# A change to a kernel

A Trainium2 kernel in raw Bass. Each change is traced through the code before it is run; then its result is given, and at the end why.

## The inputs

From the reference program:

~~~python
kernel_name = 'mk_sandwich_d1_jaxref_r4_ce00f2'
~~~

The reference program's inputs, by name, type and shape:

~~~text
L0_attn_x: float32 [8, 1024, 256]
L0_attn_norm_w: float32 [256]
L0_attn_in_proj_w: float32 [3080, 256]
L0_attn_conv_w: float32 [2560, 4]
L0_attn_conv_b: float32 [2560]
L0_attn_dt_bias: float32 [8]
L0_attn_A_log: float32 [8]
L0_attn_D_skip: float32 [8]
L0_attn_gnorm_w: float32 [512]
L0_attn_out_proj_w: float32 [256, 512]
L0_ffn_W_up: float32 [1024, 256]
L0_ffn_W_down: float32 [256, 1024]
L0_ffn_W_q: float32 [512, 256]
L0_ffn_keys: float32 [4, 64, 2, 64]
L0_ffn_down_embed: float32 [1024, 256]
L0_ffn_up_embed: float32 [1024, 256]
~~~

## The kernel

This version passes the check below. Parts that the changes do not touch are left out, as marked.

~~~python
from contextlib import ExitStack
import concourse.bass as bass
from concourse import mybir
P = 128
ALU = mybir.AluOpType
ACT = mybir.ActivationFunctionType
BF16 = mybir.dt.bfloat16
F32 = mybir.dt.float32
U32 = mybir.dt.uint32
AX_X = mybir.AxisListType.X
D = 256
DK = D // P
HEADS = 8
HD = 64
G = 128
INNER = HEADS * HD
XBC = INNER + 2 * HEADS * G
PROJ = INNER + XBC + HEADS
TAPS = 4
CHUNK = 128
CH = 2
# ... lines 22 to 24 left out
XP, BP = INNER // TOK, HEADS // 2
# ... lines 26 to 39 left out
    def __init__(self, sem, per=1):
        self.sem, self.per = sem, per
    def at(self, group, k=0):
        return group * self.per + k + 1
def later(group):
    return not (isinstance(group, int) and group == 0)
# ... lines 46 to 48 left out
    def one(self):
        self.n += 1
        return 1
    def restart(self):
        self.n = 0
def sandwich(nc, x, in_wT, norm_w, conv_w, conv_b, dt_bias, A_log, D_skip, gnorm_w, out_wT,
# ... lines 55 to 59 left out
    with ExitStack() as ctx:
        def sb(name, shape, dt=F32):
            return ctx.enter_context(nc.sbuf_tensor(name, shape, dt))
        def sem(name):
            return ctx.enter_context(nc.semaphore(name))
        def sig(name, per=1):
            return Sig(sem(name), per)
# ... lines 67 to 77 left out
        head_c = sb("head_c", [P, 3, HEADS])
        neg_a = sb("neg_a", [P, HEADS])
        tri = sb("tri", [P, P])
        ones = sb("ones", [P, P])
        ident = sb("ident", [P, P])
        ident_b = sb("ident_b", [P, P], BF16)
        zero_b = sb("zero_b", [P, P], BF16)
        mask_b = sb("mask_b", [P, 4, P], BF16)
        keep_tab = sb("keep_tab", [P, 2, NG])
        half_neg = sb("half_neg", [P, 2 * CH])
        x_in = sb("x_in", [P, CH, D])
        x_res = sb("x_res", [P, CH, D])
        u = sb("u", [P, CH, D])
        hn = sb("hn", [P, CH, D])
        hT = sb("hT", [P, DK, TOK])
        halo_sum = sb("halo_sum", [P, TILES, TAPS - 1])
        halo_part = sb("halo_part", [P, TILES, TAPS - 2])
        acc = sb("acc", [P, 2, 2, TOK])
        halo = sb("halo", [P, TILES, TAPS - 1])
        xbcT = sb("xbcT", [P, TILES, TOK])
        keep = sb("keep", [P, 2])
        dtp = sb("dtp", [P, CH, HEADS])
        dt0 = sb("dt0", [P, CH, HEADS])
        dt1 = sb("dt1", [P, CH, HEADS])
        dt2 = sb("dt2", [P, CH, HEADS])
        dte = sb("dte", [P, CH, HEADS])
        dte2 = sb("dte2", [P, CH, HEADS])
# ... lines 105 to 111 stand in the diff
        lnst = sb("lnst", [P, CH, 6])
        mv1 = sb("mv1", [P, CH, 2])
        mv2 = sb("mv2", [P, CH, 2])
        mv3 = sb("mv3", [P, CH, 2])
        rs12 = sb("rs12", [P, 2 * CH])
        shift12 = sb("shift12", [P, 2 * CH])
        neg_mean = sb("neg_mean", [P, CH])
        neg_mean4 = sb("neg_mean4", [P, CH])
        shift4 = sb("shift4", [P, CH])
        ve = sb("ve", [P, 2 * CH])
        ve3 = sb("ve3", [P, CH])
        ve4 = sb("ve4", [P, CH])
        vey = sb("vey", [P, CH])
        sumst = sb("sumst", [P, CH, 6])
        resst = sb("resst", [P, CH, 6])
        rsy = sb("rsy", [P, CH])
        rs3 = sb("rs3", [P, CH])
        rs4 = sb("rs4", [P, CH])
        Xt = sb("Xt", [P, INNER])
        Xdt = sb("Xdt", [P, INNER])
        Xw = sb("Xw", [P, INNER])
        DX = sb("DX", [P, INNER])
        Btok = sb("Btok", [P, HEADS, G])
        Ldec = sb("Ldec", [P, HEADS, CHUNK])
        sL = sb("sL", [P, HEADS, CHUNK])
# ... lines 137 to 162 left out
        Em = sb("Em", [P, CH * RH, XD, KEYS])
        W = sb("W", [P, EXPERTS])
        WT = sb("WT", [P, ET, P])
        f = sb("f", [P, CH, D])
        fst = sb("fst", [P, CH, 6])
        mvf = sb("mvf", [P, CH, 2])
        vf = sb("vf", [P, CH])
        rsf = sb("rsf", [P, CH])
        banks = [ctx.enter_context(nc.psum_tensor(f"bank{i}", [P, 512], F32)) for i in range(6)]
        ring, pairb, yb, f0 = banks[0:2], banks[2:4], banks[4], banks[5]
        fA = ctx.enter_context(nc.psum_tensor("products", [P, EXPERTS], F32))
        loaded_c = sem("loaded_c")
        loaded_in, loaded_out, loaded_w = sem("loaded_in"), sem("loaded_out"), sem("loaded_w")
        consts = sem("consts")
        folded = sem("folded")
        simw_ps, simw_sb = sem("simw_ps"), sem("simw_sb")
        x_loaded, xres_loaded = sem("x_loaded"), sem("xres_loaded")
        x_read = sig("x_read")
        stored = sem("stored")
        own_dve, own_act, own_pool = sem("own_dve"), sem("own_act"), sem("own_pool")
        arrived_dve, arrived_act, arrived_pool = sem("arrived_dve"), sem("arrived_act"), sem("arrived_pool")
# ... lines 184 to 189 stand in the diff
        conv_done, silu_done = sig("conv_done", TILES), sig("silu_done", PAIRS)
        rows_ps, decay_done = sig("rows_ps", 2 * CH), sig("decay_done", 2 * CH)
        X_ps, X_sb, z_ps, z_done = sig("X_ps", CH), sig("X_sb", CH), sig("z_ps", CH), sig("z_done", CH)
        Bt_ps, Bt_sb = sig("Bt_ps", 2 * CH), sig("Bt_sb", 2 * CH)
        sc_ps, sL_done = sig("sc_ps", 2 * CH), sig("sL_done", 2 * CH)
        Yi_ps, Yi_read = sig("Yi_ps", CH), sig("Yi_read", CH)
        Xdt_done, Xw_done, DX_done = sig("Xdt_done", CH), sig("Xw_done", CH), sig("DX_done", CH)
        S_ps, H_scaled, H_done, H_kept = sig("S_ps", CH), sig("H_scaled", CH), sig("H_done", CH), sig("H_kept")
        bounds_done = sig("bounds_done")
        Yn_ps, Yn_read = sig("Yn_ps", CH), sig("Yn_read", CH)
        y_done, sq_done = sig("y_done", CH), sig("sq_done", CH)
        yT_ps, yT_sb = sig("yT_ps", CH), sig("yT_sb", CH)
        rooty, out_ps, out_read = sig("rooty"), sig("out_ps", CH), sig("out_read")
        stats3, root3, stats4, root4 = sig("stats3"), sig("root3"), sig("stats4"), sig("root4")
        h2_done, h2T_ps, h2T_sb, xres_read = sig("h2_done"), sig("h2T_ps"), sig("h2T_sb"), sig("xres_read")
        sim_ps, sim_sb = sig("sim_ps", CH), sig("sim_sb", CH)
        A_ps = sig("A_ps", CH)
        up_ps, up_done = sig("up_ps", FT // 2), sig("up_done", FT // 2)
        earg_done, ee_done, rden_done = sig("earg_done", CH), sig("ee_done"), sig("rden_done")
        E_done, P_done, Zs_done = (sig(n, CH * RH) for n in ("E_done", "P_done", "Zs_done"))
        Z_done = sig("Z_done", CH * RH)
        clz_done, cls_done = sig("clz_done", CH), sig("cls_done", CH)
        W_part, W_done = sig("W_part", CH * (RH - 1)), sig("W_done", CH)
        WT_ps, WT_sb = sig("WT_ps", 2 * CH), sig("WT_sb", 2 * CH)
        out_part, f_ps, f_sb, x1_kept = sig("out_part"), sig("f_ps"), sig("f_sb"), sig("x1_kept")
        down_ps = sig("down_ps", CH)
        statsf, rootf, o_done = sig("statsf"), sig("rootf"), sig("o_done")
        block = ctx.enter_context(nc.Block())
        def bc(ap, axis, n):
            return ap.unsqueeze(axis).to_broadcast([*ap.shape[:axis], n, *ap.shape[axis:]])
        def heads3(ap):
            return ap.rearrange("p (h d) -> p h d", h=HEADS)
        @block.sync
# ... lines 223 to 245 left out
                    sp.dma_start(x_in[:], xv[g + 1]).then_inc(x_loaded, 16)
            def store(e):
                sp.wait_ge(o_done.sem, o_done.at(e))
                sp.dma_start(ov[e], f[:]).then_inc(stored, 16)
            rows_of(0, True)
            rows_of(1, True)
            with sp.Fori(2, NG - 1) as g:
                rows_of(g, True)
                store(g - 2)
            rows_of(NG - 1, False)
            store(NG - 3)
            store(NG - 2)
            store(NG - 1)
            sp.wait_ge(stored, 16 * NG)
        @block.gpsimd
        def _(pool):
            own = Steps()
            nc.gpsimd.memset(tri[:], 1.0).then_inc(own_pool, own.one())
            nc.gpsimd.memset(ones[:], 1.0).then_inc(own_pool, own.one())
            nc.gpsimd.memset(ident[:], 0.0).then_inc(own_pool, own.one())
            nc.gpsimd.memset(mask_b[:], 0.0).then_inc(own_pool, own.one())
# ... lines 267 to 272 stand in the diff
            nc.gpsimd.memset(keep_tab[:, 1], -FLT_MAX).then_inc(own_pool, own.one())
            pool.wait_ge(own_pool, own.n)
            nc.gpsimd.memset(keep_tab[:, :, 0:NG:SEQ], 0.0).then_inc(own_pool, own.one())
            nc.gpsimd.affine_select(out=tri[:], in_=tri[:], compare_op=ALU.is_ge, fill=0.0,
                                   base=0, pattern=[[1, P]], channel_multiplier=-1)\
                .then_inc(own_pool, own.one())
            nc.gpsimd.affine_select(out=mask_b[:], in_=mask_b[:], compare_op=ALU.is_ge, fill=MASKED,
                                   base=0, pattern=[[0, 4], [1, P]], channel_multiplier=-1)\
                .then_inc(own_pool, own.one())
# ... lines 282 to 287 stand in the diff
            pool.sem_clear(own_pool)
            own.restart()
            def mixer_norm(g):
                pool.wait_ge(stats1.sem, stats1.at(g))
                pool.sem_inc(arrived_pool, 1)
                nc.gpsimd.tensor_scalar(ve[:, 0:CH], mv1[:, :, 1], EPS, None, ALU.add).then_inc(own_pool, own.one())
                nc.gpsimd.tensor_scalar(ve[:, CH:], mv1[:, :, 1], 1.0 + EPS, EPS * EPS, ALU.mult, ALU.add)\
                    .then_inc(own_pool, own.one())
                pool.wait_ge(own_pool, own.n)
                if later(g):
                    pool.wait_ge(hn_done.sem, hn_done.at(g - 1))
                    pool.wait_ge(u_done.sem, u_done.at(g - 1))
                nc.gpsimd.tensor_tensor(rs12[:], ve[:], half_neg[:], ALU.pow).then_inc(own_pool, own.one())
                pool.sem_inc(arrived_pool, 1)
                nc.gpsimd.tensor_scalar(neg_mean[:], mv1[:, :, 0], -1.0, None, ALU.mult).then_inc(own_pool, own.one())
                pool.wait_ge(own_pool, own.n)
                nc.gpsimd.tensor_tensor(shift12[:].rearrange("p (n c) -> p n c", n=2),
                                        rs12[:].rearrange("p (n c) -> p n c", n=2), bc(neg_mean[:], 1, 2), ALU.mult)\
                    .then_inc(root1.sem, 1)
            def mixer_halo(g):
                pool.wait_ge(halo_kept.sem, halo_kept.at(g))
                if later(g):
                    pool.wait_ge(conv_done.sem, conv_done.at(g - 1, TILES - 1))
                nc.gpsimd.tensor_tensor(halo_sum[:], halo[:], cw[:, :, 0:1].to_broadcast([P, TILES, TAPS - 1]), ALU.mult)\
                    .then_inc(own_pool, own.one())
                nc.gpsimd.tensor_tensor(halo_part[:], halo[:, :, 1:], cw[:, :, 1:2].to_broadcast([P, TILES, TAPS - 2]),
                                        ALU.mult).then_inc(own_pool, own.one())
                pool.wait_ge(own_pool, own.n)
                nc.gpsimd.tensor_tensor(halo_sum[:, :, 0:2], halo_sum[:, :, 0:2], halo_part[:], ALU.add)\
                    .then_inc(own_pool, own.one())
                pool.wait_ge(own_pool, own.n)
                nc.gpsimd.tensor_tensor(halo_part[:, :, 0:1], halo[:, :, 2:3], cw[:, :, 2:3], ALU.mult)\
                    .then_inc(own_pool, own.one())
                pool.wait_ge(own_pool, own.n)
                nc.gpsimd.tensor_tensor(halo_sum[:, :, 0:1], halo_sum[:, :, 0:1], halo_part[:, :, 0:1], ALU.add)\
                    .then_inc(own_pool, own.one())
                pool.wait_ge(own_pool, own.n)
                nc.gpsimd.tensor_tensor(halo_sum[:], halo_sum[:], bc(cb[:], 2, TAPS - 1), ALU.add)\
                    .then_inc(halo_summed.sem, 1)
            def mixer_dt_abs(g):
                pool.wait_ge(dt_sb.sem, dt_sb.at(g))
                nc.gpsimd.tensor_tensor(dt0[:], dtp[:], bc(head_c[:, 0, :], 1, CH), ALU.add)\
                    .then_inc(own_pool, own.one())
                pool.wait_ge(own_pool, own.n)
                nc.gpsimd.tensor_scalar(dt2[:], dt0[:], 0.0, 2.0, ALU.max, ALU.mult).then_inc(own_pool, own.one())
                pool.wait_ge(own_pool, own.n)
                nc.gpsimd.tensor_tensor(dt1[:], dt2[:], dt0[:], ALU.subtract).then_inc(dt_abs.sem, 1)
            def mixer_dt(g):
                pool.wait_ge(dte_done.sem, dte_done.at(g))
                pool.sem_inc(arrived_pool, 1)
                nc.gpsimd.tensor_scalar(dt1[:], dte[:], 2.0, None, ALU.add).then_inc(own_pool, own.one())
                pool.wait_ge(own_pool, own.n)
                nc.gpsimd.tensor_tensor(dts[:], dt1[:], minus1[:], ALU.pow).then_inc(own_pool, own.one())
                pool.wait_ge(own_pool, own.n)
                nc.gpsimd.tensor_tensor(dt1[:], dts[:], dte[:], ALU.mult).then_inc(own_pool, own.one())
                pool.wait_ge(own_pool, own.n)
                nc.gpsimd.tensor_tensor(dte2[:], dt1[:], dt1[:], ALU.mult).then_inc(own_pool, own.one())
                pool.wait_ge(own_pool, own.n)
                nc.gpsimd.tensor_scalar(dta[:], dte2[:], 2.0 / 17, 2.0 / 15, ALU.mult, ALU.add)\
                    .then_inc(own_pool, own.one())
                for n in (13, 11, 9, 7, 5, 3, 1):
                    pool.wait_ge(own_pool, own.n)
                    nc.gpsimd.tensor_tensor(dta[:], dta[:], dte2[:], ALU.mult).then_inc(own_pool, own.one())
                    pool.wait_ge(own_pool, own.n)
                    nc.gpsimd.tensor_scalar(dta[:], dta[:], 2.0 / n, None, ALU.add).then_inc(own_pool, own.one())
                pool.wait_ge(own_pool, own.n)
                nc.gpsimd.tensor_tensor(dta[:], dta[:], dt1[:], ALU.mult).then_inc(own_pool, own.one())
                nc.gpsimd.tensor_scalar(dt2[:], dt2[:], 0.5, None, ALU.mult).then_inc(own_pool, own.one())
                pool.wait_ge(own_pool, own.n)
                if later(g):
                    pool.wait_ge(Xw_done.sem, Xw_done.at(g - 1, CH - 1))
                nc.gpsimd.tensor_tensor(dts[:], dta[:], dt2[:], ALU.add).then_inc(own_pool, own.one())
# ... lines 360 to 366 stand in the diff
                if later(g):
                    pool.wait_ge(decay_done.sem, decay_done.at(g - 1, 2 * CH - 1))
# ... lines 369 to 374 stand in the diff
                    pool.wait_ge(H_done.sem, H_done.at(g - 1, CH - 1))
                    pool.wait_ge(Yi_ps.sem, Yi_ps.at(g - 1, CH - 1))
                pool.sem_inc(arrived_pool, 1)
                nc.gpsimd.tensor_scalar(H[:], H[:], keep[:, 0:1], keep[:, 1:2], ALU.min, ALU.max)\
                    .then_inc(H_kept.sem, 1)
            def mixer_scale(g, c):
                pool.wait_ge(X_sb.sem, X_sb.at(g, c))
                if c or later(g):
                    pool.wait_ge(Yn_ps.sem, Yn_ps.at(g, c - 1))
                pool.wait_ge(da_done.sem, da_done.at(g))
                nc.gpsimd.tensor_tensor(heads3(Xdt[:]), heads3(Xt[:]), bc(dts[:, c, :], 2, HD), ALU.mult)\
                    .then_inc(Xdt_done.sem, 1)
                pool.wait_ge(Xdt_done.sem, Xdt_done.at(g, c))
                pool.wait_ge(ecum_done.sem, ecum_done.at(g))
                if c or later(g):
                    pool.wait_ge(S_ps.sem, S_ps.at(g, c - 1))
                nc.gpsimd.tensor_tensor(heads3(Xw[:]), heads3(Xdt[:]), bc(ecum[:, 1, c, :], 2, HD), ALU.mult)\
                    .then_inc(Xw_done.sem, 1)
            def mixer_decay(g, c):
                if c == 0:
                    pool.wait_ge(H_kept.sem, H_kept.at(g))
# ... lines 396 to 399 left out
                nc.gpsimd.tensor_tensor(heads3(H[:]), heads3(H[:]), bc(ecum[:, 2, c, :], 2, HD), ALU.mult)\
                    .then_inc(H_scaled.sem, 1)
            def mixer_skip(g, c):
# ... lines 403 to 405 left out
                nc.gpsimd.tensor_tensor(DX[:].rearrange("p (h d) -> p h d", h=HEADS),
                                        Xt[:].rearrange("p (h d) -> p h d", h=HEADS),
                                        bc(head_c[:, 2, :], 2, HD), ALU.mult).then_inc(DX_done.sem, 1)
            def mixer_root_y(g):
                pool.wait_ge(sq_done.sem, sq_done.at(g, CH - 1))
                pool.sem_inc(arrived_pool, 1)
                nc.gpsimd.tensor_scalar(vey[:], ssq[:], 1.0 / INNER, EPS, ALU.mult, ALU.add)\
# ... lines 413 to 415 left out
            def tail_root(t, stats, mv, scratch, dst, done):
                pool.wait_ge(stats.sem, stats.at(t))
                pool.sem_inc(arrived_pool, 1)
                nc.gpsimd.tensor_scalar(scratch[:], mv[:, :, 1], EPS, None, ALU.add).then_inc(own_pool, own.one())
                pool.wait_ge(own_pool, own.n)
                nc.gpsimd.tensor_tensor(dst[:], scratch[:], half_neg[:, 0:CH], ALU.pow).then_inc(done.sem, 1)
            def tail_root4(t):
# ... lines 423 to 425 left out
                pool.sem_inc(arrived_pool, 1)
                nc.gpsimd.tensor_scalar(ve4[:], mv3[:, :, 1], EPS, None, ALU.add).then_inc(own_pool, own.one())
                nc.gpsimd.tensor_scalar(neg_mean4[:], mv3[:, :, 0], -1.0, None, ALU.mult).then_inc(own_pool, own.one())
# ... lines 429 to 431 left out
                nc.gpsimd.tensor_tensor(shift4[:], rs4[:], neg_mean4[:], ALU.mult).then_inc(root4.sem, 1)
            def weigh(e, c, *heads):
                for h in heads:
# ... lines 435 to 441 left out
                    nc.gpsimd.tensor_tensor(Em[:, k], bc(ee[:, k, 0:XD], 2, KEYS),
                                            bc(ee[:, k, XD:XD + KEYS], 1, XD), ALU.mult).then_inc(E_done.sem, 1)
            def collect(e, c, *heads):
                flat = [Em[:, c * RH + h].rearrange("p a b -> p (a b)") for h in range(RH)]
                for h in heads:
# ... lines 447 to 451 left out
                    if h >= 2:
                        pool.wait_ge(W_part.sem, W_part.at(e, c * (RH - 1) + h - 2))
                    nc.gpsimd.tensor_tensor(W[:], flat[0] if h == 1 else W[:], flat[h], ALU.add)\
                        .then_inc(W_part.sem, 1)
                    if h == RH - 1:
                        pool.wait_ge(cls_done.sem, cls_done.at(e, c))
                        pool.wait_ge(W_part.sem, W_part.at(e, c * (RH - 1) + RH - 2))
                        nc.gpsimd.tensor_tensor(W[:, EXPERTS - 1:], W[:, EXPERTS - 1:], clsum[:, c:c + 1], ALU.add)\
                            .then_inc(W_done.sem, 1)
            def do_group(g, e, f, n):
                a, b, c = g is not None, e is not None, f is not None
                if a:
                    mixer_dt_abs(g)
                if b:
                    tail_root4(e)
                if c:
                    collect(f, 0, 2, 3)
                if a:
                    mixer_dt(g)
                    mixer_keep(g)
                if c:
# ... lines 473 to 478 stand in the diff
                if a:
                    mixer_scale(g, 0)
                    mixer_skip(g, 0)
                if b:
                    weigh(e, 0, 0)
                if a:
                    mixer_decay(g, 0)
                if b:
                    weigh(e, 0, 1, 2, 3)
                if c:
                    tail_root(f, statsf, mvf, vf, rsf, rootf)
                if a:
                    mixer_scale(g, 1)
                    mixer_skip(g, 1)
                    mixer_decay(g, 1)
                if b:
                    weigh(e, 1, 0, 1)
                if a:
                    mixer_root_y(g)
                if b:
# ... lines 499 to 516 left out
        @block.scalar
        def _(act):
            own = Steps()
            act.wait_ge(loaded_c, 16 * 9)
            nc.scalar.activation(neg_a[:], head_c[:, 1, :], ACT.Exp).then_inc(own_act, own.one())
            act.wait_ge(own_act, own.n)
            nc.scalar.mul(neg_a[:], neg_a[:], -1.0).then_inc(own_act, own.one())
            for k in range(DK):
                act.wait_ge(simw_ps, k + 1)
                nc.scalar.activation(w_sim[:, k, :], ring[k][:, :], ACT.Copy).then_inc(own_act, own.one())
            act.wait_ge(own_act, own.n)
            act.sem_inc(simw_sb, 1)
# ... lines 529 to 541 left out
            def mixer_u(g):
# ... lines 543 to 550 left out
                act.sem_inc(x_read.sem, 1)
            def mixer_hT(g):
# ... lines 553 to 555 left out
                nc.scalar.activation(hT[:], yb[:].rearrange("p (k t) -> p k t", k=DK), ACT.Copy)\
                    .then_inc(hT_sb.sem, 1)
            def mixer_dt(g):
                act.wait_ge(dt_ps.sem, dt_ps.at(g))
                if later(g):
                    act.wait_ge(da_done.sem, da_done.at(g - 1))
                nc.scalar.activation(dtp[:], yb[:, 0:CH * HEADS].rearrange("p (c h) -> p c h", c=CH), ACT.Copy)\
# ... lines 563 to 566 left out
            def silu(g, j):
                act.wait_ge(conv_done.sem, conv_done.at(g, 2 * j + 1))
                nc.scalar.activation(xbcT[:, 2 * j:2 * j + 2, :], acc[:, j % 2], ACT.Silu)\
                    .then_inc(silu_done.sem, 1)
            def mixer_pair(g, j):
                r = j % 2
                ps = ring[j % 2]
                act.wait_ge(pair_ps.sem, pair_ps.at(g, j))
                if j == 0:
                    act.wait_ge(halo_summed.sem, halo_summed.at(g))
                nc.scalar.activation(halo[:, 2 * j:2 * j + 2, :],
                                     ps[:].rearrange("p (a t) -> p a t", a=2)[:, :, TOK - TAPS + 1:], ACT.Copy)\
                    .then_inc(halo_taken.sem, 1)
                if j >= 2 or later(g):
                    act.wait_ge(silu_done.sem, silu_done.at(g, j - 2))
                for a in range(2):
                    t = 2 * j + a
                    last = nc.scalar.activation(acc[:, r, a], ps[:, a * TOK:(a + 1) * TOK], ACT.Identity,
                                                scale=cw[:, t, TAPS - 1:TAPS], bias=cb[:, t:t + 1])
                last.then_inc(pair_begun.sem, 1)
            def mixer_cum(g):
# ... lines 588 to 596 stand in the diff
                    act.wait_ge(H_done.sem, H_done.at(g - 1, CH - 1))
                nc.scalar.activation(ecum[:], cum[:], ACT.Exp).then_inc(ecum_done.sem, 1)
            def mixer_decay(g, c):
                for q in range(2):
                    act.wait_ge(rows_ps.sem, rows_ps.at(g, 2 * c + q))
                    k = 2 * c + q
                    if k >= 2 or later(g):
                        act.wait_ge(sL_done.sem, sL_done.at(g, k - 2))
                    for i in range(4):
                        h = 4 * q + i
                        last = nc.scalar.activation(Ldec[:, h, :], pairb[q][:, i * P:(i + 1) * P], ACT.Exp,
                                                    bias=ncum[:, c, h:h + 1])
                    last.then_inc(decay_done.sem, 1)
            def mixer_move(g, c):
                act.wait_ge(X_ps.sem, X_ps.at(g, c))
                if c or later(g):
                    act.wait_ge(Xw_done.sem, Xw_done.at(g, c - 1))
                if c or later(g):
                    act.wait_ge(DX_done.sem, DX_done.at(g, c - 1))
                nc.scalar.activation(Xt[:], ring[c][:], ACT.Copy).then_inc(X_sb.sem, 1)
            def mixer_B(g, c):
                for q in range(2):
# ... lines 619 to 621 left out
                    nc.scalar.activation(Btok[:, 4 * q:4 * q + 4, :],
                                         pairb[q][:].rearrange("p (h t) -> p h t", h=4), ACT.Copy)\
# ... lines 624 to 635 left out
            def mixer_yT(g, c):
# ... lines 637 to 639 left out
                nc.scalar.activation(yT[:], pairb[c][:], ACT.Copy).then_inc(yT_sb.sem, 1)
# ... lines 641 to 647 left out
            def tail_keep(t):
# ... lines 649 to 651 left out
                nc.scalar.activation(x1_late[:], x1[:], ACT.Copy).then_inc(x1_kept.sem, 1)
            def tail_h2T(t):
# ... lines 654 to 656 left out
                nc.scalar.activation(h2T[:], yb[:].rearrange("p (k t) -> p k t", k=DK), ACT.Copy)\
                    .then_inc(h2T_sb.sem, 1)
            def ffn_sim(e, c):
# ... lines 660 to 662 left out
                nc.scalar.activation(sim[:, c].rearrange("p a h k -> p (a h k)"), yb[:], ACT.Copy)\
                    .then_inc(sim_sb.sem, 1)
            def ffn_up(e, j):
# ... lines 666 to 668 left out
                nc.scalar.activation(hid[:, 2 * j:2 * j + 2, :], yb[:].rearrange("p (a t) -> p a t", a=2), ACT.Silu)\
# ... lines 670 to 686 left out
            def ffn_WT(e, c):
                for q in range(2):
# ... lines 689 to 693 left out
                    nc.scalar.activation(WT[:, 4 * q:4 * q + 4, :],
                                         pairb[q][:].rearrange("p (h t) -> p h t", h=4), ACT.Copy)\
                        .then_inc(WT_sb.sem, 1)
            def ffn_out(e):
# ... lines 698 to 700 left out
                nc.scalar.activation(f[:], f0[:].rearrange("p (c d) -> p c d", c=CH), ACT.Copy).then_inc(f_sb.sem, 1)
# ... lines 702 to 799 left out
        @block.vector
        def _(dve):
# ... lines 802 to 805 left out
            for k in range(DK):
                last = V.tensor_scalar(w_in[:, k, :], w_in[:, k, :], nw[:, k:k + 1], None, ALU.mult)
                last.then_inc(own_dve, own.one())
            dve.wait_ge(own_dve, own.n)
            dve.sem_inc(folded, 1)
# ... lines 811 to 833 left out
            def mixer_conv(g, j):
# ... lines 835 to 840 left out
                for a in range(2):
                    t = 2 * j + a
                    V.scalar_tensor_tensor(acc[:, r, a, 0:TAPS - 1], ps[:, a * TOK:a * TOK + TAPS - 1],
                                           cw[:, t, TAPS - 1:TAPS], halo_sum[:, t, :], ALU.mult, ALU.add)\
                        .then_inc(own_dve, own.one())
                before = [0, 0]
                for k in range(TAPS - 1):
                    ahead = TAPS - 1 - k
                    for a in range(2):
# ... lines 850 to 852 left out
                        ins = V.scalar_tensor_tensor(acc[:, r, a, ahead:], ps[:, a * TOK:(a + 1) * TOK - ahead],
                                                     cw[:, t, k:k + 1], acc[:, r, a, ahead:], ALU.mult, ALU.add)
# ... lines 855 to 859 left out
            def mixer_scores(g, c):
                for q in range(2):
# ... lines 862 to 865 left out
                    V.tensor_tensor(sL[:, 4 * q:4 * q + 4, :], pairb[q][:].rearrange("p (h t) -> p h t", h=4),
                                    Ldec[:, 4 * q:4 * q + 4, :], ALU.mult).then_inc(sL_done.sem, 1)
            def mixer_state(g, c):
# ... lines 869 to 872 left out
                V.tensor_tensor(heads3(yv[:, c]), heads3(ring[1 - c][:]), bc(ecum[:, 0, c, :], 2, HD), ALU.mult)\
                    .then_inc(Yi_read.sem, 1)
            def mixer_step(g, c):
                dve.wait_ge(H_scaled.sem, H_scaled.at(g, c))
                dve.wait_ge(S_ps.sem, S_ps.at(g, c))
                V.tensor_tensor(H[:], H[:], ring[c][:], ALU.add).then_inc(H_done.sem, 1)
            def mixer_gate(g, c):
                dve.wait_ge(Yi_read.sem, Yi_read.at(g, c))
                dve.wait_ge(Yn_ps.sem, Yn_ps.at(g, c))
                V.tensor_tensor(yv[:, c], yv[:, c], yb[:], ALU.add).then_inc(Yn_read.sem, 1)
                dve.wait_ge(Yn_read.sem, Yn_read.at(g, c))
                dve.wait_ge(z_done.sem, z_done.at(g, c))
                V.tensor_tensor(yv[:, c], yv[:, c], zs[:, c], ALU.mult).then_inc(y_done.sem, 1)
            def tail_sum(t):
# ... lines 887 to 891 left out
                for c in range(CH):
                    last = V.scalar_tensor_tensor(v[:, c, :], pairb[0][:, c * D:(c + 1) * D], rsy[:, c:c + 1],
                                                  u[:, c, :], ALU.mult, ALU.add)
# ... lines 895 to 902 left out
            def tail_residual(t):
                dve.wait_ge(root3.sem, root3.at(t))
                for c in range(CH):
                    V.tensor_scalar(v[:, c, :], v[:, c, :], mv2[:, c, 0:1], rs3[:, c:c + 1],
                                    ALU.subtract, ALU.mult).then_inc(own_dve, own.one())
# ... lines 908 to 912 left out
                V.tensor_tensor(x1[:], v[:], x_res[:], ALU.add).then_inc(xres_read.sem, 1)
# ... lines 914 to 920 left out
            def ffn_best(e, c):
                dve.wait_ge(sim_sb.sem, sim_sb.at(e, c))
                dve.sem_inc(arrived_dve, 1)
# ... lines 924 to 933 left out
                V.tensor_tensor(rows[:, :, 0:XD], sim[:, c, 0, :, 0:XD], bc(s8[:, c, 0, :, 0], 2, XD),
                                ALU.subtract).then_inc(own_dve, own.one())
                for s in range(2):
                    at = XD + KEYS + s * TOP
                    V.tensor_tensor(rows[:, :, at:at + TOP], s8[:, c, s], bc(s8[:, c, s, :, 0], 2, TOP),
                                    ALU.subtract).then_inc(own_dve, own.one())
                V.tensor_tensor(rows[:, :, XD:XD + KEYS], sim[:, c, 1], bc(s8[:, c, 1, :, 0], 2, KEYS),
                                ALU.subtract).then_inc(earg_done.sem, 1)
                if c == CH - 1:
# ... lines 943 to 945 left out
                    V.tensor_scalar(cmask[:], i8b[:], float(XD), None, ALU.is_ge).then_inc(own_dve, own.one())
            def ffn_choose(e):
# ... lines 948 to 950 left out
                for first, rows, n in CAND:
                    V.tensor_tensor(prod[:, :, at:at + rows * n].rearrange("p h (r n) -> p h r n", n=n),
                                    bc(top_x[:, :, first:first + rows], 3, n), bc(top_y[:, :, 0:n], 2, rows),
                                    ALU.mult).then_inc(own_dve, own.one())
# ... lines 955 to 959 left out
                V.tensor_tensor(chosen[:], prod[:], bc(p8[:, :, TOP - 1], 2, NC), ALU.is_ge)\
                    .then_inc(own_dve, own.one())
                dve.wait_ge(own_dve, own.n)
                V.tensor_tensor(psel[:], chosen[:], prod[:], ALU.mult).then_inc(own_dve, own.one())
                dve.wait_ge(own_dve, own.n)
                V.tensor_reduce(den[:], psel[:], AX_X, ALU.add).then_inc(own_dve, own.one())
# ... lines 966 to 970 left out
                for first, rows, n in CAND:
                    V.tensor_tensor(masked[:, :, at:at + rows * n].rearrange("p h (r n) -> p h r n", n=n),
                                    psel[:, :, at:at + rows * n].rearrange("p h (r n) -> p h r n", n=n),
                                    bc(cmask[:, :, first:first + rows], 3, n), ALU.mult).then_inc(own_dve, own.one())
# ... lines 975 to 977 left out
            def ffn_last(e, c):
# ... lines 979 to 982 left out
                V.scalar_tensor_tensor(clz[:, c], clz[:, c], last_a[:, 0:1], bc(rden[:, c], 2, NC),
                                       ALU.mult, ALU.mult).then_inc(clz_done.sem, 1)
            def ffn_mask(e, c, *heads):
                for h in heads:
# ... lines 987 to 989 left out
                    V.scalar_tensor_tensor(flat, flat, p8[:, k, TOP - 1:TOP], flat, ALU.is_ge, ALU.mult)\
                        .then_inc(P_done.sem, 1)
            def ffn_times(e, c, *heads):
                for h in heads:
# ... lines 994 to 996 left out
                    V.tensor_tensor(flat, flat, fA[:], ALU.mult).then_inc(Z_done.sem, 1)
# ... lines 998 to 1005 left out
            def ffn_store(e):
                dve.wait_ge(rootf.sem, rootf.at(e))
                for c in range(CH):
                    V.tensor_scalar(f[:, c, :], f[:, c, :], mvf[:, c, 0:1], rsf[:, c:c + 1],
                                    ALU.subtract, ALU.mult).then_inc(own_dve, own.one())
                dve.wait_ge(own_dve, own.n)
                dve.wait_ge(x1_kept.sem, x1_kept.at(e))
                V.tensor_tensor(f[:], f[:], x1_late[:], ALU.add).then_inc(o_done.sem, 1)
# ... lines 1014 to 1084 left out
            for k in range(INNER // P):
                V.tensor_scalar(w_out[:, k, :], w_out[:, k, :], gw[:, k:k + 1], None, ALU.mult)\
                    .then_inc(own_dve, own.one())
            dve.wait_ge(own_dve, own.n)
            dve.sem_inc(folded, 1)
# ... lines 1090 to 1097 left out
        @block.tensor
        def _(pe):
            mm = nc.tensor.matmul
            pe.wait_ge(consts, 1)
            pe.wait_ge(loaded_c, 16 * 9)
            for k in range(DK):
                for s in range(2 * RH):
                    last = mm(ring[k][:, s * KEYS:(s + 1) * KEYS], hid[0:64, s, k * P:(k + 1) * P],
# ... lines 1106 to 1110 left out
            def mixer_hT(g, e):
# ... lines 1112 to 1114 left out
                elif later(g):
                    pe.wait_ge(cum_sb.sem, cum_sb.at(g - 1))
                for c in range(CH):
                    for k in range(DK):
                        last = nc.tensor.transpose(yb[:, k * TOK + c * P:k * TOK + (c + 1) * P],
                                                   hn[:, c, k * P:(k + 1) * P], ident[:])
                last.then_inc(hT_ps.sem, 1)
            def mixer_dt(g):
# ... lines 1123 to 1125 left out
                for c in range(CH):
                    for k in range(DK):
                        last = mm(yb[:, c * HEADS:(c + 1) * HEADS], hT[:, k, c * P:(c + 1) * P],
                                  w_in[:, k, INNER + XBC:], start=k == 0, stop=k == DK - 1)
                last.then_inc(dt_ps.sem, 1)
            def mixer_pair(g, j):
                if j == 0:
                    pe.wait_ge(hT_sb.sem, hT_sb.at(g))
                    if later(g):
                        pe.wait_ge(Yi_read.sem, Yi_read.at(g - 1, CH - 1))
                elif j == 1:
                    if later(g):
                        pe.wait_ge(H_done.sem, H_done.at(g - 1, CH - 1))
                elif j in (4, 5):
                    pe.wait_ge(z_done.sem, z_done.at(g, j - 4))
                else:
                    pe.wait_ge(conv_done.sem, conv_done.at(g, 2 * j - 3))
                for a in range(2):
                    at = INNER + (2 * j + a) * P
                    for k in range(DK):
                        last = mm(ring[j % 2][:, a * TOK:(a + 1) * TOK], w_in[:, k, at:at + P], hT[:, k, :],
                                  start=k == 0, stop=k == DK - 1)
                last.then_inc(pair_ps.sem, 1)
            def mixer_cum(g, e):
                pe.wait_ge(da_done.sem, da_done.at(g))
# ... lines 1151 to 1158 stand in the diff
                for k in range(DK):
                    last = mm(ring[c][:], hT[:, k, c * P:(c + 1) * P], w_in[:, k, 0:INNER],
# ... lines 1161 to 1166 stand in the diff
                    elif c:
                        pe.wait_ge(sL_done.sem, sL_done.at(g, q))
                    elif later(g):
                        if q == 0:
                            pe.wait_ge(out_read.sem, out_read.at(g - 1))
                        else:
                            pe.wait_ge(yT_sb.sem, yT_sb.at(g - 1, CH - 1))
# ... lines 1174 to 1180 stand in the diff
                pe.wait_ge(silu_done.sem, silu_done.at(g, XP - 1))
                if c == 0:
                    pe.wait_ge(conv_done.sem, conv_done.at(g, TILES - 3))
                else:
                    pe.wait_ge(Yi_read.sem, Yi_read.at(g, 0))
                for i in range(INNER // P):
                    last = nc.tensor.transpose(ring[c][:, i * P:(i + 1) * P],
                                               xbcT[:, i, c * P:(c + 1) * P], ident[:])
                last.then_inc(X_ps.sem, 1)
            def mixer_B(g, c):
                pe.wait_ge(silu_done.sem, silu_done.at(g, XP + BP - 1))
                for q in range(2):
                    pe.wait_ge(decay_done.sem, decay_done.at(g, 2 * c + q))
                    for i in range(4):
                        last = nc.tensor.transpose(pairb[q][:, i * P:(i + 1) * P],
                                                   xbcT[:, INNER // P + 4 * q + i, c * P:(c + 1) * P], ident[:])
                    last.then_inc(Bt_ps.sem, 1)
            def mixer_Yi(g, c):
                pe.wait_ge(silu_done.sem, silu_done.at(g, PAIRS - 1))
                if c == 0:
                    pe.wait_ge(H_kept.sem, H_kept.at(g))
# ... lines 1202 to 1204 left out
                for h in range(HEADS):
                    last = mm(ring[1 - c][:, h * HD:(h + 1) * HD],
                              xbcT[:, INNER // P + HEADS + h, c * P:(c + 1) * P], H[:, h * HD:(h + 1) * HD],
                              start=True, stop=True)
                last.then_inc(Yi_ps.sem, 1)
            def mixer_scores(g, c):
                for q in range(2):
                    pe.wait_ge(Bt_sb.sem, Bt_sb.at(g, 2 * c + q))
                    for i in range(4):
                        h = 4 * q + i
                        last = mm(pairb[q][:, i * P:(i + 1) * P], xbcT[:, INNER // P + h, c * P:(c + 1) * P],
                                  xbcT[:, INNER // P + HEADS + h, c * P:(c + 1) * P], start=True, stop=True)
                    last.then_inc(sc_ps.sem, 1)
            def mixer_S(g, c):
                pe.wait_ge(Xw_done.sem, Xw_done.at(g, c))
                pe.wait_ge(X_sb.sem, X_sb.at(g, c))
                for h in range(HEADS):
                    last = mm(ring[c][:, h * HD:(h + 1) * HD], Btok[:, h, :], Xw[:, h * HD:(h + 1) * HD],
                              start=True, stop=True)
                last.then_inc(S_ps.sem, 1)
            def mixer_Yn(g, c, e, n):
# ... lines 1226 to 1231 left out
                else:
                    pe.wait_ge(cum_sb.sem, cum_sb.at(g))
                pe.wait_ge(DX_done.sem, DX_done.at(g, c))
                mm(yb[:], ident[:], DX[:], start=True, stop=False)
                pe.wait_ge(Xdt_done.sem, Xdt_done.at(g, c))
                pe.wait_ge(sL_done.sem, sL_done.at(g, 2 * c + 1))
                for h in range(HEADS):
                    last = mm(yb[:, h * HD:(h + 1) * HD], sL[:, h, :], Xdt[:, h * HD:(h + 1) * HD],
                              start=False, stop=h == HEADS - 1)
                last.then_inc(Yn_ps.sem, 1)
            def mixer_yT(g, c):
                pe.wait_ge(y_done.sem, y_done.at(g, c))
                pe.wait_ge(sL_done.sem, sL_done.at(g, 2 * (CH - 1) + c))
                for i in range(INNER // P):
                    last = nc.tensor.transpose(pairb[c][:, i * P:(i + 1) * P], yv[:, c, i * P:(i + 1) * P],
                                               ident[:])
                last.then_inc(yT_ps.sem, 1)
            def mixer_out(g, c):
                pe.wait_ge(folded, 2)
                pe.wait_ge(yT_sb.sem, yT_sb.at(g, c))
                for i in range(INNER // P):
                    last = mm(pairb[0][:, c * D:(c + 1) * D], yT[:, i * P:(i + 1) * P], w_out[:, i, :],
                              start=i == 0, stop=i == INNER // P - 1)
                last.then_inc(out_ps.sem, 1)
            def tail_h2T(t, g):
# ... lines 1257 to 1261 left out
                for c in range(CH):
                    for k in range(DK):
                        last = nc.tensor.transpose(yb[:, k * TOK + c * P:k * TOK + (c + 1) * P],
                                                   hn[:, c, k * P:(k + 1) * P], ident[:])
                last.then_inc(h2T_ps.sem, 1)
            def ffn_sim(e, c):
# ... lines 1268 to 1271 left out
                for k in range(DK):
                    last = mm(yb[:], h2T[:, k, c * P:(c + 1) * P], w_sim[:, k, :], start=k == 0, stop=k == DK - 1)
                last.then_inc(sim_ps.sem, 1)
            def ffn_A(e, c):
                if c or later(e):
                    pe.wait_ge(Z_done.sem, Z_done.at(e, c * RH - 1))
                for q in range(2):
                    for k in range(DK):
                        last = mm(fA[:, q * 512:(q + 1) * 512], h2T[:, k, c * P:(c + 1) * P],
# ... lines 1281 to 1283 left out
            def ffn_up(e, j, g=None):
                if j == 0:
                    pe.wait_ge(sim_sb.sem, sim_sb.at(e, 1))
                elif g is not None:
                    pe.wait_ge(cum_sb.sem, cum_sb.at(g))
                else:
                    pe.wait_ge(up_done.sem, up_done.at(e, j - 1))
                for a in range(2):
                    for k in range(DK):
                        last = mm(yb[:, a * TOK:(a + 1) * TOK], w_up[:, k, (2 * j + a) * P:(2 * j + a + 1) * P],
                                  h2T[:, k, :], start=k == 0, stop=k == DK - 1)
                last.then_inc(up_ps.sem, 1)
            def ffn_WT(e, c, g):
                pe.wait_ge(W_done.sem, W_done.at(e, c))
                for q in range(2):
# ... lines 1299 to 1304 left out
                    for i in range(4):
                        last = nc.tensor.transpose(pairb[q][:, i * P:(i + 1) * P],
                                                   W[:, (4 * q + i) * P:(4 * q + i + 1) * P], ident[:])
                    last.then_inc(WT_ps.sem, 1)
            def ffn_down(e, c):
                if c == 0:
# ... lines 1311 to 1313 left out
                    mm(f0[:], zero_b[:], mask_b[:].rearrange("p h t -> p (h t)"), start=True, stop=False)
                for i in range(FT):
                    last = mm(f0[:, c * D:(c + 1) * D], hid[:, i, c * P:(c + 1) * P], w_down[:, i, :],
                              start=False, stop=False)
                last.then_inc(down_ps.sem, 1)
            def ffn_out(e, c):
                for q in range(2):
                    pe.wait_ge(WT_sb.sem, WT_sb.at(e, 2 * c + q))
                    for i in range(4):
                        last = mm(f0[:, c * D:(c + 1) * D], WT[:, 4 * q + i, :], w_ue[:, 4 * q + i, :], start=False,
# ... lines 1324 to 1449 left out
~~~

## The check

Each version is built for the chip and then run in the instruction-level simulator with its race detector on. The run must end, and the outputs must be finite and agree with the reference within bounds. A version can fail by a data race, a semaphore race, a deadlock, NaN or inf, wrong values, a read of memory that it has not written, or a refusal by the build. The simulator fills memory that was never written with NaN and refuses most reads of bytes that still belong to an earlier tile. The race detector takes semaphore waits and drains, with what follows from them, as order. Queue order serves between TensorE's matmuls and transposes, except in the row-tile case below; on another engine it does not order a compute instruction's write after an earlier compute instruction's read, whatever the distance. It also counts as data races, when nothing orders them, two engines on one PSUM bank and 32-partition quadrant, reads included; two matmuls from different row tiles of one tiling mode into one bank and quadrant; and two Pool instructions in which different Q7 cores both read or both write the same 16 partitions, the cores being counted from each operand's start partition. A wait on an engine's compute instruction covers its earlier compute instructions. Most reads of SBUF or PSUM bytes last written under another tensor's name are refused, padding included.

## Change 1, to the kernel above

~~~diff
--- before.py
+++ after.py
@@ -105,7 +105,13 @@
         dta = sb("dta", [P, CH, HEADS])
         minus1 = sb("minus1", [P, CH, HEADS])
         dts = sb("dts", [P, CH, HEADS])
-        da = sb("da", [P, CH, HEADS])
+        da = sb("da", [P, 4, 2 * CH * HEADS])
+        cumT = sb("cumT", [P, P])
+        cum_rest = sb("cum_rest", [P, P])
+        cum_parts = sb("cum_parts", [P, P], BF16)
+        minus_a = sb("minus_a", [P, 1])
+        minus_b = sb("minus_b", [P, 1])
+        pick = sb("pick", [P, CH * HEADS], BF16)
         cum = sb("cum", [P, 3, CH, HEADS])
         ecum = sb("ecum", [P, 3, CH, HEADS])
         ncum = sb("ncum", [P, CH, HEADS])
@@ -184,6 +190,7 @@
         stats1, root1, u_done = sig("stats1"), sig("root1"), sig("u_done")
         hn_done, hT_ps, hT_sb = sig("hn_done"), sig("hT_ps"), sig("hT_sb")
         dt_ps, dt_sb, dt_abs, dte_done, da_done = (sig(n) for n in ("dt_ps", "dt_sb", "dt_abs", "dte_done", "da_done"))
+        parts_done = sig("parts_done")
         cum_ps, cum_sb, cum_diff, ecum_done = (sig(n) for n in ("cum_ps", "cum_sb", "cum_diff", "ecum_done"))
         pair_ps, pair_begun = sig("pair_ps", PAIRS), sig("pair_begun", PAIRS)
         halo_taken, halo_kept, halo_summed = sig("halo_taken", PAIRS), sig("halo_kept"), sig("halo_summed")
@@ -267,6 +274,10 @@
             nc.gpsimd.memset(zero_b[:], 0.0).then_inc(own_pool, own.one())
             nc.gpsimd.memset(halo[:], 0.0).then_inc(own_pool, own.one())
             nc.gpsimd.memset(H[:], 0.0).then_inc(own_pool, own.one())
+            nc.gpsimd.memset(da[:], 0.0).then_inc(own_pool, own.one())
+            nc.gpsimd.memset(pick[:], 0.0).then_inc(own_pool, own.one())
+            nc.gpsimd.memset(minus_a[:], -1.0).then_inc(own_pool, own.one())
+            nc.gpsimd.memset(minus_b[:], -1.0).then_inc(own_pool, own.one())
             nc.gpsimd.memset(minus1[:], -1.0).then_inc(own_pool, own.one())
             nc.gpsimd.memset(half_neg[:], -0.5).then_inc(own_pool, own.one())
             nc.gpsimd.memset(keep_tab[:, 0], FLT_MAX).then_inc(own_pool, own.one())
@@ -282,6 +293,15 @@
             nc.gpsimd.affine_select(out=ident[:], in_=ident[:], compare_op=ALU.not_equal, fill=1.0,
                                    base=0, pattern=[[-1, P]], channel_multiplier=1)\
                 .then_inc(own_pool, own.one())
+            for first, minus in ((64, minus_a), (96, minus_b)):
+                nc.gpsimd.affine_select(out=minus[:], in_=minus[:], compare_op=ALU.is_ge, fill=0.0,
+                                       base=-first, pattern=[[0, 1]], channel_multiplier=1)\
+                    .then_inc(own_pool, own.one())
+            for block in range(3):
+                pool.wait_ge(own_pool, own.n)
+                nc.gpsimd.affine_select(out=pick[:], in_=pick[:], compare_op=ALU.not_equal, fill=1.0,
+                                       base=-32 * (block + 1), pattern=[[-1, CH * HEADS]], channel_multiplier=1)\
+                    .then_inc(own_pool, own.one())
             pool.wait_ge(own_pool, own.n)
             nc.gpsimd.tensor_copy(ident_b[:], ident[:]).then_inc(consts, 1)
             pool.wait_ge(own_pool, own.n)
@@ -360,7 +380,10 @@
                 pool.wait_ge(own_pool, own.n)
                 if later(g):
                     pool.wait_ge(rows_ps.sem, rows_ps.at(g - 1, 2 * CH - 1))
-                nc.gpsimd.tensor_tensor(da[:], dts[:], bc(neg_a[:], 1, CH), ALU.mult).then_inc(da_done.sem, 1)
+                nc.gpsimd.tensor_tensor(dta[:], dts[:], bc(neg_a[:], 1, CH), ALU.mult).then_inc(own_pool, own.one())
+                pool.wait_ge(own_pool, own.n)
+                nc.gpsimd.tensor_copy(da[:, :, 0:CH * HEADS], bc(dta[:].rearrange("p c h -> p (c h)"), 1, 4))\
+                    .then_inc(da_done.sem, 1)
             def mixer_cum(g):
                 pool.wait_ge(cum_sb.sem, cum_sb.at(g))
                 nc.gpsimd.tensor_tensor(cum[:, 1], cum[:, 2], cum[:, 0], ALU.subtract).then_inc(own_pool, own.one())
@@ -369,6 +392,23 @@
                 pool.wait_ge(own_pool, own.n)
                 pool.sem_inc(arrived_pool, 1)
                 nc.gpsimd.tensor_scalar(ncum[:], cum[:, 0], -1.0, None, ALU.mult).then_inc(cum_diff.sem, 1)
+            def mixer_parts(g):
+                if later(g):
+                    pool.wait_ge(rows_ps.sem, rows_ps.at(g - 1, 2 * CH - 1))
+                pool.sem_inc(arrived_pool, 1)
+                nc.gpsimd.tensor_copy(cum_parts[:], cumT[:]).then_inc(own_pool, own.one())
+                pool.wait_ge(own_pool, own.n)
+                nc.gpsimd.tensor_scalar(cum_rest[:], cum_parts[:], minus_a[:, 0:1], None, ALU.mult)\
+                    .then_inc(own_pool, own.one())
+                pool.wait_ge(own_pool, own.n)
+                nc.gpsimd.tensor_tensor(cum_rest[:], cum_rest[:], cumT[:], ALU.add).then_inc(own_pool, own.one())
+                pool.wait_ge(own_pool, own.n)
+                nc.gpsimd.tensor_copy(cum_parts[:], cum_rest[:]).then_inc(own_pool, own.one())
+                pool.wait_ge(own_pool, own.n)
+                nc.gpsimd.tensor_scalar(cumT[:], cum_parts[:], minus_b[:, 0:1], None, ALU.mult)\
+                    .then_inc(own_pool, own.one())
+                pool.wait_ge(own_pool, own.n)
+                nc.gpsimd.tensor_tensor(cum_parts[:], cum_rest[:], cumT[:], ALU.add).then_inc(parts_done.sem, 1)
             def mixer_keep(g):
                 pool.wait_ge(bounds_done.sem, bounds_done.at(g))
                 if later(g):
@@ -473,6 +513,7 @@
                     collect(f, 1, 1, 2, 3)
                 if a:
                     mixer_cum(g)
+                    mixer_parts(g)
                 if n is not None:
                     mixer_norm(n)
                     mixer_halo(n)
@@ -588,9 +629,10 @@
                 act.wait_ge(cum_ps.sem, cum_ps.at(g))
                 if later(g):
                     act.wait_ge(ecum_done.sem, ecum_done.at(g - 1))
+                    act.wait_ge(parts_done.sem, parts_done.at(g - 1))
                 nc.scalar.activation(cum[:, 0:3:2],
-                                     yb[:, 0:2 * CH * HEADS].rearrange("p (a c h) -> p a c h", a=2, c=CH), ACT.Copy)\
-                    .then_inc(cum_sb.sem, 1)
+                                     yb[:, 0:2 * CH * HEADS].rearrange("p (a c h) -> p a c h", a=2, c=CH), ACT.Copy)
+                nc.scalar.activation(cumT[:], yb[:, P:2 * P], ACT.Copy).then_inc(cum_sb.sem, 1)
             def mixer_exp(g):
                 act.wait_ge(cum_diff.sem, cum_diff.at(g))
                 if later(g):
@@ -1151,8 +1193,9 @@
                 if e is not None:
                     pe.wait_ge(up_done.sem, up_done.at(e, 1))
                 n = CH * HEADS
-                mm(yb[:, 0:n], tri[:], da[:].rearrange("p c h -> p (c h)"), start=True, stop=True)
-                mm(yb[:, n:2 * n], ones[:], da[:].rearrange("p c h -> p (c h)"), start=True, stop=True)\
+                mm(yb[:, 0:n], tri[:], da[:, 0, 0:n], start=True, stop=True)
+                mm(yb[:, n:2 * n], ones[:], da[:, 0, 0:n], start=True, stop=True)
+                mm(yb[:, P:2 * P], da[:].rearrange("p a b -> p (a b)"), tri[:], start=True, stop=True)\
                     .then_inc(cum_ps.sem, 1)
             def mixer_z(g, c):
                 pe.wait_ge(conv_done.sem, conv_done.at(g, 2 * (2 + c) + 1))
@@ -1161,6 +1204,8 @@
                               start=k == 0, stop=k == DK - 1)
                 last.then_inc(z_ps.sem, 1)
             def mixer_rows(g, c, f):
+                if c == 0:
+                    pe.wait_ge(parts_done.sem, parts_done.at(g))
                 for q in range(2):
                     if c == 0 and f is not None:
                         pe.wait_ge(WT_sb.sem, WT_sb.at(f, CH + q))
@@ -1174,7 +1219,8 @@
                     mm(pairb[q][:], ident_b[:], mask_b[:].rearrange("p h t -> p (h t)"), start=True, stop=False)
                     for i in range(4):
                         h = 4 * q + i
-                        last = mm(pairb[q][:, i * P:(i + 1) * P], da[:, c, h:h + 1].to_broadcast([P, P]), tri[:],
+                        k = c * HEADS + h
+                        last = mm(pairb[q][:, i * P:(i + 1) * P], pick[:, k:k + 1].to_broadcast([P, P]), cum_parts[:],
                                   start=False, stop=i == 3)
                     last.then_inc(rows_ps.sem, 1)
             def mixer_X(g, c):
~~~

### Trace

1. Hunks in order.
- H1: `da` becomes [P,4,32] fp32. New tensors are `cumT`, `cum_rest` [P,P] fp32, `cum_parts` [P,P] bf16, `minus_a`, `minus_b` [P,1] and `pick` [P,16] bf16.
- H2: one new semaphore, `parts_done`, per=1.
- H3: Pool memsets of `da`, `pick`, `minus_a`, `minus_b`.
- H4: `affine_select` on `minus_a`, `minus_b`, and three on `pick`. The loop variable is named `block`.
- H5: `dts*neg_a` goes to `dta`, then is copied four times into `da[:, :, 0:16]`. `da_done` moves to the copy.
- H6: new Pool `mixer_parts`, on `cumT`, `cum_rest`, `cum_parts`.
- H7: it is called straight after `mixer_cum(g)`.
- H8: ACT waits for `parts_done(g-1)` and adds a copy `yb[:,128:256]` to `cumT`. `cum_sb` moves to that copy.
- H9: PE gets a third matmul into `yb[:,128:256]`, which carries `cum_ps`.
- H10: PE `mixer_rows` waits for `parts_done(g)` at c=0.
- H11: the rows matmul becomes broadcast `pick` times `cum_parts`.

2. Does `for block in range(3)` break the later `@block.scalar`? The loop sits inside `def _(pool)`, so `block` is a local of that function. The outer name keeps the `nc.Block()`.

3. Constants. The new memsets precede `pool.wait_ge(own_pool, own.n)`, so every select follows its memset.
- `minus_a`: predicate p-64 >= 0 keeps -1, otherwise fill 0. It is -1 on partitions 64..127. `minus_b` is -1 on 96..127.
- `pick`: the expression is p - 32(b+1) - k, and 1.0 is filled where it equals 0. Column k gets ones at 32+k, 64+k, 96+k. For k=15 these are 47, 79, 111.
- Each in-place select has its own wait in front. The `ident_b` copy that raises `consts` follows a wait on all of them, and PE opens with `pe.wait_ge(consts, 1)`.

4. `cumT` values. The stationary operand `da.rearrange("p a b -> p (a b)")` is [128,128], with column 32a+b. So out[32a+b, t] = sum over p of da[p,a,b]*tri[p,t].
- `tri` keeps t-p >= 0, so this is the running sum up to token t for k=b<16, repeated in four quadrants.
- Columns b=16..31 hold the memset zero under the name `da` and are never rewritten. Those rows are 0, so no NaN appears.
- Flat k = c*8+h matches `dta.rearrange("p c h -> p (c h)")` and `k = c * HEADS + h`.

5. The three-way split, by partition range, with x = `cumT`.
- `cum_parts` = hi = bf16(x).
- `cum_rest` = hi*minus_a + x. This is x on 0..63 and r1 = x-hi on 64..127.
- `cum_parts` = bf16(`cum_rest`): hi on 0..63, mid = bf16(r1) on 64..127.
- `cumT` = `cum_parts`*minus_b: 0 on 0..95, -mid on 96..127.
- Final `cum_parts` = bf16(`cum_rest`+`cumT`): hi on 32..63, mid on 64..95, bf16(r1-mid) on 96..127.
- The matmul gives out[m,t] = sum over p of pick[p,k]*parts[p,t] = hi+mid+lo, added in fp32. Three 8-bit significands give about 24 bits. The old product da-broadcast times `tri` gave the same running sum on every row m, so the values agree to fp32 rounding.

6. Is `cumT` written before Pool reads it? `mixer_parts` has no `cum_sb` wait of its own. `mixer_cum(g)`, called on the line before, opens with `pool.wait_ge(cum_sb.sem, cum_sb.at(g))`, and `cum_sb` now rides on the `cumT` copy. That wait also covers ACT's earlier `cum` copy. There is still one increment per group: g=0 waits for 1, g=1 for 2, the last group for NG.

7. Does ACT overwrite `cumT` early? In group g it waits for `parts_done.at(g-1)` = g, raised by the last Pool instruction that touches `cumT`. For g=0 no earlier access exists. Inside `mixer_parts` every instruction after the first has `pool.wait_ge(own_pool, own.n)` before it, including the overwrite of `cumT` after its read.

8. `cum_parts` between Pool and PE.
- PE reads after `parts_done.at(g)` at c=0. c=1 comes later on the same queue.
- Pool rewrites in group g after `rows_ps.at(g-1, 3)` = 4g, the last rows matmul of the previous group.
- `cum_rest` and `cum_parts` written in group g against Pool's own last instruction of g-1: Pool has waited for `cum_sb(g)`, which ACT raised after waiting for `parts_done(g-1)`. The order follows through ACT.

9. `da` against PE's reads. The readers are now the three `mixer_cum` matmuls of g-1, and Pool writes after `rows_ps.at(g-1, 3)`. Those rows matmuls waited for `parts_done(g-1)`, which followed `cum_sb(g-1)`, which followed `cum_ps(g-1)` on the third matmul. The chain is all semaphores.
- `dta` is overwritten after the wait that covers `dts = dta + dt2`.
- Next group's `dta` write against this copy's read: ACT's `mixer_dt(g+1)` waits for `da_done.at(g)` before `dtp`, and Pool waits for `dt_sb(g+1)` in `mixer_dt_abs`. The increment of `dt_sb` is in omitted lines 563 to 566. `mixer_scale(g,0)` closes it in print: Pool itself waits for `da_done.at(g)`.

10. PSUM bank `yb`. The third matmul writes columns 128..255 of 512. The Trainium skill, PSUM — Partial Sum Buffer, states that a first matmul clears the written-bits of the bank and not the data, so columns 0..31 survive, and nothing here accumulates. All three use 128 rows, so there is one row tile. ACT reads only after `cum_ps`. Later PE writers wait for `cum_sb`, now on the last ACT read. The waits before PE `mixer_cum` are unchanged and guard the whole bank.

11. Can it deadlock? Pool needs `cum_sb(g)` and `rows_ps(g-1)`. PE rows(g,0) previously led to `decay_done`, which already needed `ncum` from Pool's `mixer_cum(g)`. The new wait adds only `mixer_parts`, which follows directly and needs nothing from rows(g). ACT's `parts_done(g-1)` belongs to an earlier group. The PE and ACT group orders and Pool's loop-end clearing of `own_pool` are left out. The extra `own.one()` counts are computed by the same counter.

12. Legality and space.
- Pool touches SBUF only, and all operands start at partition 0. The pointer scalars are fp32 [P,1].
- The matmul operands are bf16 with bf16, after a bf16 mask matmul in the same group. The zero-step stationary operand now has a 2-byte element. The Trainium skill, TensorE: Matmul & The Clock Gate, allows the fast weight load a column step from -1,023 to 1,024, which includes 0.
- On mixed bf16 and fp32 operands of a Pool `tensor_tensor` the Trainium skill does not say.
- Growth is about 1.8 KiB per partition and one semaphore. The total cannot be formed.

13. No fault follows from the printed lines. The riskiest new access is Pool's first read of `cumT` in `mixer_parts`, closed by `pool.wait_ge(cum_sb.sem, cum_sb.at(g))` in the preceding `mixer_cum`. What remains open is SBUF room and the mixed-dtype Pool operations, both at build time. The forecast is a pass.

Verdict before the run: it passes the check (chance of passing: 82 in 100).

### Result

The version passed the check. It also gave the right result on a Trainium2 chip.

## Why change 1 passed

A near version failed with a data race:

~~~text
RaceCondition: Serialization hazard (Pool instruction with Q7 core 0 reading SBUF partitions 96-111 then Pool instruction with Q7 core 6 reading SBUF partitions 96-111): the earlier instruction is Pool instruction #72 and engine Pool is only synchronized with Pool instructions through #71 when the current instruction issues; two Q7 cores both reading, or both writing, the same 16 SBUF partitions at the same time can corrupt data and hang the Pool engine (seen on trn2 hardware). Make the Pool engine wait for the earlier instruction's completion before it issues the current one.
Earlier instruction:
[cut]
~~~

From that version to this one:

~~~diff
--- before.py
+++ after.py
@@ -110,4 +110,6 @@
         cum_rest = sb("cum_rest", [P, P])
         cum_parts = sb("cum_parts", [P, P], BF16)
+        minus_a = sb("minus_a", [P, 1])
+        minus_b = sb("minus_b", [P, 1])
         pick = sb("pick", [P, CH * HEADS], BF16)
         cum = sb("cum", [P, 3, CH, HEADS])
@@ -275,4 +277,6 @@
             nc.gpsimd.memset(da[:], 0.0).then_inc(own_pool, own.one())
             nc.gpsimd.memset(pick[:], 0.0).then_inc(own_pool, own.one())
+            nc.gpsimd.memset(minus_a[:], -1.0).then_inc(own_pool, own.one())
+            nc.gpsimd.memset(minus_b[:], -1.0).then_inc(own_pool, own.one())
             nc.gpsimd.memset(minus1[:], -1.0).then_inc(own_pool, own.one())
             nc.gpsimd.memset(half_neg[:], -0.5).then_inc(own_pool, own.one())
@@ -290,4 +294,8 @@
                                    base=0, pattern=[[-1, P]], channel_multiplier=1)\
                 .then_inc(own_pool, own.one())
+            for first, minus in ((64, minus_a), (96, minus_b)):
+                nc.gpsimd.affine_select(out=minus[:], in_=minus[:], compare_op=ALU.is_ge, fill=0.0,
+                                       base=-first, pattern=[[0, 1]], channel_multiplier=1)\
+                    .then_inc(own_pool, own.one())
             for block in range(3):
                 pool.wait_ge(own_pool, own.n)
@@ -388,14 +396,18 @@
                 if later(g):
                     pool.wait_ge(rows_ps.sem, rows_ps.at(g - 1, 2 * CH - 1))
+                pool.sem_inc(arrived_pool, 1)
                 nc.gpsimd.tensor_copy(cum_parts[:], cumT[:]).then_inc(own_pool, own.one())
                 pool.wait_ge(own_pool, own.n)
-                nc.gpsimd.tensor_tensor(cum_rest[:], cumT[:], cum_parts[:], ALU.subtract).then_inc(own_pool, own.one())
-                pool.wait_ge(own_pool, own.n)
-                nc.gpsimd.tensor_copy(cum_parts[64:], cum_rest[64:]).then_inc(own_pool, own.one())
-                pool.wait_ge(own_pool, own.n)
-                nc.gpsimd.tensor_tensor(cum_rest[96:], cum_rest[96:], cum_parts[96:], ALU.subtract)\
+                nc.gpsimd.tensor_scalar(cum_rest[:], cum_parts[:], minus_a[:, 0:1], None, ALU.mult)\
                     .then_inc(own_pool, own.one())
                 pool.wait_ge(own_pool, own.n)
-                nc.gpsimd.tensor_copy(cum_parts[96:], cum_rest[96:]).then_inc(parts_done.sem, 1)
+                nc.gpsimd.tensor_tensor(cum_rest[:], cum_rest[:], cumT[:], ALU.add).then_inc(own_pool, own.one())
+                pool.wait_ge(own_pool, own.n)
+                nc.gpsimd.tensor_copy(cum_parts[:], cum_rest[:]).then_inc(own_pool, own.one())
+                pool.wait_ge(own_pool, own.n)
+                nc.gpsimd.tensor_scalar(cumT[:], cum_parts[:], minus_b[:, 0:1], None, ALU.mult)\
+                    .then_inc(own_pool, own.one())
+                pool.wait_ge(own_pool, own.n)
+                nc.gpsimd.tensor_tensor(cum_parts[:], cum_rest[:], cumT[:], ALU.add).then_inc(parts_done.sem, 1)
             def mixer_keep(g):
                 pool.wait_ge(bounds_done.sem, bounds_done.at(g))
~~~

The riskiest place is `mixer_parts`, which treats partitions 64..127 and 96..127 differently. The message states the deciding rule, and the check lists it: different Q7 cores must not both read, or both write, the same 16 partitions unordered, cores counted from each operand's start partition. In the near version, `cum_rest[96:]` puts core 0 on 96-111; a full-range Pool instruction puts core 6 there (6 × 16 = 96). Its last instruction, `tensor_copy(cum_parts[96:], cum_rest[96:]).then_inc(parts_done.sem, 1)`, has no `pool.wait_ge(own_pool, own.n)` directly behind it, while the other slices are followed by one. It must be #72: of the lines that differ, no other starts at partition 96 and goes unwaited. The next full-range Pool read is likely the other party; the message prints neither line.

The passing version has the same unwaited tail. What protects it is the operands: `nc.gpsimd.tensor_tensor(cum_parts[:], cum_rest[:], cumT[:], ALU.add)` starts at partition 0, so each core stays on its own 16 partitions, and `minus_a`, `minus_b` do the partition selection by multiplication.

The Trainium skill, GPSIMD Engine Reference, says consecutive Pool instructions are no barrier between cores. No chip run of the near version is shown.

The trace in hindsight. The forecast was right. Step 3 is wrong in "Each in-place select has its own wait in front": of the new selects only the three on `pick` have one, while those on `minus_a` and `minus_b` rest on the `pool.wait_ge(own_pool, own.n)` after the memsets, which is enough. Step 12 decided it with "all operands start at partition 0", but filed that under legality and never tied it to the Q7-core rule or to the unwaited last instruction of `mixer_parts`. Step 13 ranked the `cumT` read, closed correctly in step 6, as riskiest. Step 9 cited an increment in left-out lines, then closed on the printed `da_done` wait; step 11 rested on left-out group orders and loop-end clearing. The result settles SBUF room, the extra semaphore, mixed-dtype Pool operands and the zero-step bf16 stationary operand, and the chip run confirms the three-part split of step 5.

To carry over. When a change adds Pool instructions, check each operand's start partition; where two Pool instructions both read or both write the same partitions from different starts, a Pool wait that covers the earlier one's completion, or an explicit Pool drain, must stand between them, also when the earlier one ends a function and signals another engine. Full-range operands with a per-partition 0/-1 multiplier avoid the hazard.
